# A change to a kernel

A Trainium2 kernel in raw Bass. Each change is traced through the code before it is run; then its result is given, and at the end why.

## The inputs

From the reference program:

~~~python
kernel_name = 'mk_gnn_preln_d4_gnn_r32_cd4fd2'
~~~

The reference program's inputs, by name, type and shape:

~~~text
x: float32 [3125, 64]
src: int32 [53125]
dst: int32 [53125]
edge_attr_64: float32 [53125, 64]
edge_weight: float32 [53125]
L1_gnn_W: float32 [64, 64]
L1_gnn_b: float32 [64]
L2_gnn_W_self: float32 [64, 64]
L2_gnn_W_neigh: float32 [64, 64]
L3_gnn_msg_W1: float32 [192, 128]
L3_gnn_msg_b1: float32 [128]
L3_gnn_msg_W2: float32 [128, 64]
L3_gnn_msg_b2: float32 [64]
L3_gnn_node_W1: float32 [128, 128]
L3_gnn_node_b1: float32 [128]
L3_gnn_node_W2: float32 [128, 64]
L3_gnn_node_b2: float32 [64]
L3_gnn_ln_scale: float32 [64]
L3_gnn_ln_offset: float32 [64]
~~~

## The kernel

This version passes the check below. Parts that the changes do not touch are left out, as marked.

~~~python
from contextlib import ExitStack
import concourse.bass as bass
from concourse import mybir
F32 = mybir.dt.float32
F16 = mybir.dt.float16
BF16 = mybir.dt.bfloat16
I32 = mybir.dt.int32
ALU = mybir.AluOpType
ACT = mybir.ActivationFunctionType
AX = mybir.AxisListType
N = 3125
E = 53125
D = 64
HID = 128
P = 128
NC = -(-N // P)
NPAD = NC * P
LASTN = N - (NC - 1) * P
T = -(-E // P)
FULL = E // P
TAIL = E - FULL * P
G = 4
Q = 4
IT = T // (G * Q)
ROUNDS = -(-NC // 4)
# ... lines 26 to 28 left out
W = 128
assert T == G * Q * IT
WIDE = -(-N // 16) * 16
LAST_ROWS = WIDE - (NC - 1) * P
PAIRS = T // 2
PW = 20
PC = NC * PW
PS = 8
ITB = PAIRS // PS
AW = N - 1 + PW
KC = 20
SUB, KS = 32, 6
SUBS = P // SUB
KD = SUBS * KS
TK = T + KC
# ... lines 44 to 46 left out
GW = 64
GROUPS = T // G
EARLY = 3 * 4 * P + 12
HALVES = (slice(0, 12), slice(12, NC))
PIECES = (slice(0, 7), slice(7, 13), slice(13, 19), slice(19, NC))
# ... lines 52 to 57 stand in the diff
NPASS = 7
def general_path(nc, sem, base_row, x, src, dst, edge_attr, edge_weight, w1, b1, w2s, w2n, mw1, mb1, mw2, mb2,
                 nw1, nb1, nw2, nb2, ln_scale, ln_offset, out):
    with ExitStack() as ctx:
        def sb(name, shape, dt=F32):
            return ctx.enter_context(nc.sbuf_tensor(name, shape, dt))
# ... lines 64 to 73 left out
        wcol = sb("general_wcol", [P, 4 * P])
        ident = sb("general_ident", [P, P])
# ... lines 76 to 81 left out
        w1_sb = sb("general_w1_sb", [D, D])
# ... lines 83 to 101 left out
        cur = sb("general_cur", [GP, NC, D])
        tmp = sb("general_tmp", [GP, NC, D])
        total = sb("general_total", [GP, NC, D])
        st_a = sb("general_st_a", [GP, NC])
        st_b = sb("general_st_b", [GP, NC])
# ... lines 107 to 113 left out
        acc_t = sb("general_acc_t", [D, N + W])
# ... lines 115 to 117 left out
        X = sb("general_X", [P, Q, G, 2 * D])
# ... lines 119 to 127 left out
        big = ctx.enter_context(nc.psum_tensor("general_big", [P, 4, 512], F32))
        seg = ctx.enter_context(nc.psum_tensor("general_seg", [P, 4, 512], F32))
        big_nodes = big[:, :, :].rearrange("p a b -> p (a b)")[0:GP, 0:NC * D].rearrange("p (c d) -> p c d", d=D)
# ... lines 131 to 134 left out
        gathered = [sem(f"gathered{q}") for q in range(Q)]
        idx_ready = [sem(f"idx_ready{q}") for q in range(Q)]
        onehot_ready = [sem(f"onehot_ready{q}") for q in range(Q)]
        seg_done = [sem(f"seg_done{q}") for q in range(Q)]
# ... lines 139 to 148 left out
        acc_step = sem("acc_step")
# ... lines 150 to 156 left out
        ev = sem
        def on_sync(sp):
# ... lines 159 to 186 left out
            def l3_loads(it, q, base, edges):
# ... lines 188 to 199 left out
                _, nodes = nc.values_load_multi_w_load_instructions(
# ... lines 201 to 261 left out
        def on_scalar(act):
            for free in x_t_ready + hid_ready + msg_ready:
                act.sem_inc(free, 1)
            def copy_idx(n, g, it, q):
                act.wait_ge(seg_done[q], 1 + n)
                nc.scalar.copy(idx[:, q, :], src_i[:, bass.ds(it * (Q * G) + q * G, G)]).then_inc(idx_ready[q], 1)
# ... lines 268 to 318 left out
        def on_tensor(pe):
# ... lines 320 to 367 left out
            rows = lambda q, j: X[:, q, j, 0:D]
# ... lines 369 to 407 left out
            with pe.Fori(0, IT) as it:
                for s in range(Q + 3):
# ... lines 410 to 417 left out
                    if 1 <= s <= Q:
# ... lines 419 to 425 left out
                        for j in range(G):
                            op = nc.tensor.matmul(big[:, 2 + r, j * P:(j + 1) * P], prw[:, q, j, :],
                                                  onehot_t[:, q, j * P:(j + 1) * P], start=False, stop=True,
                                                  skip_group_check=True)
# ... lines 430 to 467 left out
        def on_vector(dve):
# ... lines 469 to 471 left out
            def link(op):
                links[0] += 1
                op.then_inc(dve_chain, 1)
                dve.wait_ge(dve_chain, links[0])
            def per_node(v):
                return v[:, :].rearrange("p (c a) -> p c a", a=1).broadcast_to([GP, NC, D])
# ... lines 478 to 496 left out
            def edge_pass(n, weighted=False, acc=acc_t, rows=D, l3=False):
                with dve.Fori(0, IT) as it:
# ... lines 499 to 512 left out
                    for q in range(Q):
                        base = it * (Q * G) + q * G
                        bank = q % 2 if l3 else q
                        _, nodes = nc.values_load_multi_w_load_instructions(
# ... lines 517 to 519 left out
                        for j in range(G):
                            dve.wait_ge(acc_step, Q * G + n * T + base + j)
                            window = acc[:, bass.ds(nodes[j], W)]
# ... lines 523 to 615 left out
def dense_path(nc, sem, base_row, pair_row, x, src, dst, edge_attr, edge_weight, w1, b1, w2s, w2n, mw1, mb1, mw2, mb2,
               nw1, nb1, nw2, nb2, ln_scale, ln_offset, out):
    with ExitStack() as ctx:
        def sb(name, shape, dt=F32):
            return ctx.enter_context(nc.sbuf_tensor(name, shape, dt))
# ... lines 621 to 624 left out
        A = sb("A", [P, NC, AW], F16)
        a_words = A[:, :, :].rearrange("p s d -> p (s d)").bitcast(F32)
        carved = {"prep": 0, "l3": 0}
        def carve(phase, n):
            at = carved[phase]
# ... lines 630 to 644 left out
        wcol = sb("wcol", [P, TK])
        ident = sb("ident", [P, P])
        iota_p = sb("iota_p", [P, 1])
        iota_8 = sb("iota_8", [P, P, 8], F16)
        iota_r = sb("iota_r", [P, PC], F16)
# ... lines 650 to 652 left out
        w1_sb = sb("w1_sb", [D, D])
# ... lines 654 to 656 left out
        cur = sb("cur", [P, NC, D])
        pair = sb("pair", [P, NC * 2 * D])
        acc_mem = sb("acc_mem", [P, (8 * PC + 2 * 8 * P + 4 * TK) // 2])
        st_a = sb("st_a", [P, NC])
        st_b = sb("st_b", [P, NC])
# ... lines 662 to 664 left out
        dinv0 = sb("dinv0", [P, NC])
        dinv0sq = sb("dinv0sq", [P, NC])
# ... lines 667 to 701 stand in the diff
        hot_d = cur_h[:, 0:SUB * KD].rearrange("p (v k) -> p v k", k=KD)
        iota_d = cur_h[:, SUB * KD:2 * SUB * KD].rearrange("p (v u k) -> p v u k", u=SUBS, k=KS)
        w_near = cur_h[:, 2 * SUB * KD:2 * SUB * KD + 4 * KD].bitcast(BF16).rearrange("p (t v) -> p t v", v=4)
        w_res = src_i[:, 0:T].bitcast(F32)
        X = carve("l3", Q * G * 2 * D).rearrange("p (q j d) -> p q j d", q=Q, j=G)
        onehot3 = carve("l3", Q * G * GW).rearrange("p (q j w) -> p q j w", q=Q, j=G)
# ... lines 708 to 726 left out
        nw2_sb = carve("l3", D)
        nb2_bc = carve("l3", D)
# ... lines 729 to 734 stand in the diff
        big_nodes = big[:, :, :].rearrange("p a b -> p (a b)")[:, 0:NC * D].rearrange("p (c d) -> p c d", d=D)
        banks = [big[:, b, :] for b in range(4)] + [seg[:, b, :] for b in range(4)]
# ... lines 737 to 740 left out
        lanes_ready, hot_r_ready = sem("lanes_ready"), sem("hot_r_ready")
        window_built, window_kept = sem("window_built"), sem("window_kept")
        hot_d_ready, hot_d_used = sem("hot_d_ready"), sem("hot_d_used")
        bases_loaded = sem("bases_loaded")
        gathered = [sem(f"gathered{q}") for q in range(Q)]
        idx_ready = [sem(f"idx_ready{q}") for q in range(Q)]
        onehot_ready = [sem(f"onehot_ready{q}") for q in range(Q)]
        seg_done = [sem(f"seg_done{q}") for q in range(Q)]
# ... lines 749 to 758 left out
        acc_step = sem("acc_step")
# ... lines 760 to 764 left out
        ev = sem
        def round_nodes(n, k):
            return big[:, (n * ROUNDS + k) % 4, 0:4 * D].rearrange("p (c d) -> p c d", d=D)
        def per_node(v):
            return v[:, :].rearrange("p (c a) -> p c a", a=1).broadcast_to([P, NC, D])
        def load_nodes(eng, row, at, n, top):
            _, v = nc.values_load_multi_w_load_instructions(
                row[0:1, bass.ds(at, n)], engines=[eng.engine], min_val=0, max_val=top,
                skip_runtime_bounds_check_because="node or tile numbers, bounded where they were made")
            return v
# ... lines 775 to 800 left out
        def load_bases(act):
            act.wait_ge(pads, 4)
            for c in range(4):
                tiles = min(P, T - c * P)
# ... lines 805 to 813 left out
            nc.scalar.copy(st_d[:, 0:1], ones[:, :]).then_inc(fills, 1)
        def on_sync(sp):
            sp.wait_ge(ev("drel_t_ready"), 1)
            flat_t = drel_t.rearrange("p (c e) -> p c e", e=P)
            sp.dma_start(drel_flat[0:3 * P * P].rearrange("(c p e) -> p c e", p=P, e=P), flat_t[:, 0:3, :]).then_inc(drel_stored, 16)
# ... lines 819 to 827 stand in the diff
                         (mb1_sb, mb1.rearrange("(p a) -> p a", a=1)), (mw2_sb, mw2),
                         (nw1_ah[0:D, :], nw1[D:2 * D, :]), (nw1_ah[D:2 * D, :], nw1[0:D, :]),
# ... lines 830 to 841 left out
            def l3_loads(it, q, base, edges):
                sp.wait_ge(hid_done[q % 2], 1 + 2 * it + q // 2)
                if edges == G * P:
                    sp.dma_start(X[:, q, :, D:2 * D],
                                 edge_attr[bass.ds(base * P, G * P), :].rearrange("(j e) d -> e j d", e=P)).then_inc(edges_loaded[q], 16)
# ... lines 847 to 865 left out
            sp.dma_start(out[(NC - 1) * P:N, :], xs[0:LASTN, NC - 1, :]).then_inc(ev("out_stored"), 16)
            sp.wait_ge(ev("out_stored"), 48)
        def pad_edges(pool):
# ... lines 869 to 875 left out
            pool.memset(ident[:, :], 0.0).then_inc(ev("ident_cleared"), 1)
# ... lines 877 to 885 left out
            pool.memset(hot_l[:, 1, :, :], 0.0).then_inc(fills, 1)
        def on_gpsimd(pool):
            pool_links = [0]
            def pool_link(op):
                pool_links[0] += 1
                op.then_inc(pool_chain, 1)
# ... lines 892 to 900 stand in the diff
                            pool.indirect_dma_start(
                                out=rows[:, q, j, 0:D], out_offset=None, in_=table,
                                in_offset=bass.IndirectOffsetOnAxis(ap=idx[:, q, j:j + 1], axis=0)).then_inc(gathered[q], 16)
            def rows_summed(it, q):
                pool.wait_ge(seg_done[q], 1 + it)
# ... lines 906 to 910 left out
            pool.tensor_tensor(drel_t.rearrange("p (c e) -> p c e", e=P), dst_t.rearrange("p (c e) -> p c e", e=P),
                               group_base_f.rearrange("p (c a) -> p c a", a=1).broadcast_to([P, 4, P]),
                               ALU.subtract).then_inc(ev("drel_t_ready"), 1)
# ... lines 914 to 916 left out
            pool.tensor_tensor(total, xs[:, :, :], per_node(st_c), ALU.subtract).then_inc(ev("centred0"), 1)
# ... lines 918 to 921 left out
            pool.memset(A[:, :, N - PW:AW], 0.0).then_inc(ev("edges_cleared"), 1)
# ... lines 923 to 946 left out
        def steps(eng, stages):
            longest = max(lag for lag, _ in stages)
            peeled = -(-longest // Q)
            def one_step(it, s, first, last):
                for lag, f in stages:
                    if first <= s - lag < last:
                        f(it + (s - lag) // Q, (s - lag) % Q)
            for s in range(peeled * Q):
                one_step(0, s, 0, GROUPS)
            with eng.Fori(peeled, IT) as it:
                for s in range(Q):
                    one_step(it, s, -longest, Q)
            for s in range(longest):
                one_step(IT, s, -longest, 0)
        def copy_idx(it, q):
            nc.scalar.copy(idx[:, q, :], src_i[:, bass.ds(it * (Q * G) + q * G, G)]).then_inc(idx_ready[q], 1)
        def on_scalar(act):
# ... lines 964 to 979 left out
            def keep_windows(it, degrees):
                bases = load_nodes(act, pair_row, it * PS, PS, N - 1)
                for k in range(PS):
                    act.wait_ge(window_built, it * PS + (PS + 1 + k))
                    act.wait_ge(window_kept, it * PS + (k + 4))
                    nc.scalar.copy(A[:, :, bass.ds(bases[k], PW)],
                                   big[:, k % 4, 0:PC].rearrange("p (s d) -> p s d", d=PW)).then_inc(window_kept, 1)
                    if degrees and k == PS - 2:
                        act.wait_ge(hot_d_used, it)
                        nc.scalar.copy(deg[:, bass.ds(it - 1, 1), :], seg[:, 0:1, 0:4]).then_inc(ev("deg_kept"), 1)
# ... lines 990 to 993 left out
            nc.scalar.copy(src_i[:, :], banks[5][:, 0:TK]).then_inc(ev("src_kept"), 1)
            def copy_sums(n):
                for k in range(ROUNDS):
                    cols = min(4 * P, WIDE - 4 * k * P)
                    act.wait_ge(ev("sums_ps"), n * ROUNDS + k + 1)
                    if n * ROUNDS + k >= 2:
                        act.wait_ge(ev("sums_nodes"), n * ROUNDS + k - 1)
                    nc.scalar.copy(sums_t[:, k % 2, 0:cols], seg[:, 2 + k % 2, 0:cols]).then_inc(ev("sums_t"), 1)
# ... lines 1002 to 1004 left out
            for q in range(Q):
                copy_idx(0, q)
# ... lines 1007 to 1021 stand in the diff
                n = min(4, NC - 4 * k) * P
                act.wait_ge(ev("h_ps_L2"), k + 1)
                if k >= 2:
                    act.wait_ge(ev("turn2_used"), k - 1)
                nc.scalar.copy(turn2_ring[:, k % 2, 0:n], seg[:, k % 2, 0:n]).then_inc(ev("h_t_L2"), 1)
            for k in range(ROUNDS):
                n = min(4, NC - 4 * k) * P
                act.wait_ge(ev("h_ps_L3"), k + 1)
                nc.scalar.copy(h_t[:, 4 * k * P:4 * k * P + n], seg[D:2 * D, k % 4, 0:n]).then_inc(ev("h_t_L3"), 1)
            for k in range(ROUNDS):
                chunks = min(4, NC - 4 * k)
                act.wait_ge(ev("pr_ps"), k + 1)
                nc.scalar.copy(pr_sb[:, 4 * k:4 * k + chunks, :],
                               big[:, k % 4, 0:chunks * HID].rearrange("p (c h) -> p c h", h=HID)).then_inc(ev("pr_copied"), 1)
# ... lines 1036 to 1043 left out
            def copy_rows(it, q):
# ... lines 1045 to 1047 left out
                nc.scalar.copy(x_t[:, r, :], big[:, r, :]).then_inc(x_t_ready[r], 1)
            def hidden(it, q):
                r, k = q % 2, it * 2 + q // 2
                act.wait_ge(hid_done[r], k + 3)
                act.wait_ge(msg_done[r], k + 1)
                nc.scalar.activation(hid_t[:, r, :], big[:, 2 + r, :], ACT.Relu, bias=mb1_sb).then_inc(hid_ready[r], 1)
            def message(it, q):
# ... lines 1055 to 1063 stand in the diff
            for k in range(ROUNDS):
                n = min(4, NC - 4 * k) * P
                act.wait_ge(ev("y1_ps"), k + 1)
                if k >= 2:
                    act.wait_ge(ev("y1_used"), k - 1)
                nc.scalar.activation(y1_t[:, k % 2, 0:n], seg[:, k % 4, 0:n], ACT.Relu, bias=nb1_sb).then_inc(ev("y1_ready"), 1)
        def on_tensor(pe):
# ... lines 1071 to 1074 left out
            pe.sem_inc(window_built, PS)
# ... lines 1076 to 1126 left out
            pe.wait_ge(window_kept, PAIRS + 4)
            def dense_sums(n):
# ... lines 1129 to 1140 left out
                for k in range(ROUNDS):
# ... lines 1142 to 1144 left out
                    for s in range(NC):
                        if k == 0:
# ... lines 1147 to 1152 stand in the diff
                    if k:
                        turn_round(k - 1)
                turn_round(ROUNDS - 1)
            for n in range(3):
# ... lines 1157 to 1189 stand in the diff
            pe.wait_ge(ev("nb_ready"), 1)
            for k in range(ROUNDS + 1):
# ... lines 1192 to 1211 left out
            for k in range(ROUNDS):
# ... lines 1213 to 1215 left out
                for c in range(4 * k, min(4 * k + 4, NC)):
                    op = nc.tensor.matmul(big[:, k % 4, (c % 4) * HID:(c % 4 + 1) * HID], h_t[:, c * P:(c + 1) * P], mw1_r, start=True, stop=True)
                op.then_inc(ev("pr_ps"), 1)
            pe.wait_ge(ev("pr_copied"), ROUNDS)
            pe.wait_ge(ld_l3, 15 * 16)
# ... lines 1221 to 1227 stand in the diff
                    op = nc.tensor.transpose(big[:, r, j * P:(j + 1) * P], X[:, q, j, :], ident[:, :])
                op.then_inc(transposed[r], 1)
            def hidden_sums(it, q):
# ... lines 1231 to 1236 left out
                nc.tensor.matmul(big[:, 2 + r, :], prw[:, q, :], onehot_t[:, q, :], start=False, stop=True).then_inc(hid_done[r], 1)
            def message_sums(it, q):
# ... lines 1239 to 1242 left out
                for j in range(G):
                    op = nc.tensor.matmul(seg[:, 2 + r, j * D:(j + 1) * D], hid_t[:, r, j * P:(j + 1) * P],
                                          mw2_sb, start=False, stop=True, skip_group_check=True)
                op.then_inc(msg_done[r], 1)
# ... lines 1247 to 1260 stand in the diff
                    cols = slice(4 * k * P, 4 * k * P + n)
                    if k >= 4:
                        pe.wait_ge(ev("y1_ready"), k - 3)
                    nc.tensor.matmul(seg[:, k % 4, 0:n], nw1_ah, acc_mem[:, cols], start=True, stop=True).then_inc(ev("y1_ps"), 1)
# ... lines 1265 to 1270 left out
        def on_vector(dve):
            dve.sem_inc(acc_step, Q)
            links = [0]
            def link(op):
                links[0] += 1
                op.then_inc(dve_chain, 1)
                dve.wait_ge(dve_chain, links[0])
# ... lines 1278 to 1295 left out
            def split3(value, parts, rest):
                link(dve.tensor_copy(parts(0), value))
                link(dve.tensor_tensor(rest, value, parts(0), ALU.subtract))
                link(dve.tensor_copy(parts(1), rest))
# ... lines 1300 to 1306 stand in the diff
                        op = dve.tensor_scalar(onehot[:, q, j, :], iota_r[:, 0:GW], drel[:, bass.ds(t, 1)], wcol[:, bass.ds(t, 1)],
                                               ALU.is_equal, ALU.mult)
# ... lines 1309 to 1320 stand in the diff
                dve.tensor_scalar(onehot_t[:, q, :], drel_bc[:, q, :], iota_p[0:GW, 0:1], None, ALU.is_equal).then_inc(onehot_t_ready[q], 1)
            dve.wait_ge(ld_edges, 13 * 16)
# ... lines 1323 to 1328 left out
            dve.tensor_scalar(src_lo, raw_src, P - 1, None, ALU.bitwise_and).then_inc(ev("src_lo_ready"), 1)
            link(dve.tensor_scalar(src_hi, raw_src, 7, None, ALU.logical_shift_right))
            link(dve.scalar_tensor_tensor(key_rest, src_hi, float(PW), raw_dst, ALU.mult, ALU.add))
            dve.tensor_tensor(rows_of(key_r_t), rows_of(key_rest), per_tile(pair_base), ALU.subtract).then_inc(ev("key_r_t_ready"), 1)
            dve.wait_ge(ev("key_r_t_ready"), 1)
            link(dve.tensor_tensor(rows_of(key_rest), rows_of(raw_dst), per_tile(next_base), ALU.not_equal))
            dve.scalar_tensor_tensor(key_b_t, key_rest, float(NO_KEY), src_hi, ALU.mult, ALU.add).then_inc(ev("key_b_t_ready"), 1)
# ... lines 1336 to 1341 left out
            dve.tensor_scalar(st_c[:, :], st_a[:, :], 1.0 / D, None, ALU.mult).then_inc(ev("mean0_ready"), 1)
# ... lines 1343 to 1352 left out
            def same_as(out_, keys, lanes, wide):
                return dve.tensor_tensor(out_, keys.rearrange("p (a k) -> p a k", a=1).broadcast_to([P, lanes, wide]),
                                         iota_8[:, 0:lanes, 0:wide], ALU.is_equal)
            def window_hots(it, degrees):
                for h in range(2):
# ... lines 1358 to 1360 left out
                    for k in range(4 * h, 4 * h + 4):
# ... lines 1362 to 1365 left out
                        op.then_inc(hot_r_ready, 1)
                        if degrees and k == 2:
                            dve.wait_ge(ev("rel_ready"), it * SUBS)
                            dve.wait_ge(hot_d_used, it - 1)
                            dve.tensor_tensor(hot_d, rel.rearrange("p (a k) -> p a k", a=1).broadcast_to([P, SUB, KD]),
                                              iota_d.rearrange("p v u k -> p v (u k)"), ALU.is_equal).then_inc(hot_d_ready, 1)
# ... lines 1372 to 1385 left out
            link(dve.tensor_scalar(squared[:, 0, :], st_c[:, :], 1.0 / D, EPS, ALU.mult, ALU.add))
            link(dve.tensor_scalar(squared[:, 1, :], deg[:, :, 0], 1.0, None, ALU.max))
            link(dve.tensor_copy(rdeg[:, :], squared[:, 1, :]))
            link(dve.tensor_scalar(st_c[:, :], deg[:, :, 0], 0.0, None, ALU.is_gt))
# ... lines 1390 to 1402 stand in the diff
            link(dve.tensor_scalar(deg[:, :, 1], st_c[:, :], 1.0, None, ALU.add))
            link(dve.tensor_scalar(dinv1[:, :], deg[:, :, 1], 0.0, None, ALU.is_gt))
            link(dve.tensor_tensor(st_c[:, :], deg[:, :, 1], dinv1[:, :], ALU.mult))
            link(dve.tensor_tensor(st_c[:, :], st_c[:, :], dinv1[:, :], ALU.subtract))
# ... lines 1407 to 1409 left out
            for n in range(3):
                for k in range(ROUNDS):
                    cols = slice(4 * k, min(4 * k + 4, NC))
                    rows = slice(0, LAST_ROWS if k == ROUNDS - 1 else P)
                    wide = cols.stop - cols.start
                    sums = round_nodes(n, k)[rows, 0:wide, :]
# ... lines 1416 to 1426 left out
                    else:
                        dve.sem_inc(ev("sums_read"), 1)
                        link(dve.scalar_tensor_tensor(xs[:, cols, :], total[:, cols, :], 0.25, xs[:, cols, :], ALU.mult, ALU.add))
                        centre(cur[:, :, :], xs[:, :, :], hop, cols)
            invsqrt()
            link(dve.tensor_tensor(st_b[:, :], st_b[:, :], dinv1[:, :], ALU.mult))
            for cols in HALVES:
# ... lines 1434 to 1442 stand in the diff
                conv = cur[:, cols, :]
                link(dve.tensor_tensor(conv, big_nodes[:, cols, :], per_node(dinv1)[:, cols, :], ALU.mult))
                link(dve.tensor_tensor(conv, conv, per_feature(b1_bc[:, :])[:, cols, :], ALU.add))
                link(dve.scalar_tensor_tensor(xs[:, cols, :], conv, 0.0, xs[:, cols, :], ALU.max, ALU.add))
# ... lines 1447 to 1453 left out
            for k in range(ROUNDS):
                cols = slice(4 * k, min(4 * k + 4, NC))
                rows = slice(0, LAST_ROWS if k == ROUNDS - 1 else P)
# ... lines 1457 to 1476 left out
            link(dve.memset(mb2_sum, 0.0))
            link(dve.memset(ones_bf, 1.0))
# ... lines 1479 to 1485 stand in the diff
                dve.wait_ge(ev("y1_used"), min(2 * m + 2, ROUNDS))
                link(dve.tensor_tensor(nb[:, cols, :], big_nodes[:, cols, :], per_feature(nb2_bc)[:, cols, :], ALU.add))
                centre(cur[:, :, :], nb, scratch, cols)
                link(dve.tensor_tensor(cur[:, cols, :], cur[:, cols, :], per_feature(scale_bc)[:, cols, :], ALU.mult))
            invsqrt()
            for cols in HALVES:
                link(dve.tensor_tensor(cur[:, cols, :], cur[:, cols, :], per_node(st_b)[:, cols, :], ALU.mult))
                dve.tensor_tensor(xs[:, cols, :], xs[:, cols, :], cur[:, cols, :], ALU.add).then_inc(ev("out_ready"), 1)
        return {'load_edges': load_edges, 'load_bases': load_bases, 'pad_edges': pad_edges, 'early_done': early_done, 'sync': on_sync, 'gpsimd': on_gpsimd, 'scalar': on_scalar, 'tensor': on_tensor, 'vector': on_vector}
def build(nc, *args):
    dst = args[2]
    with ExitStack() as ctx:
# ... lines 1498 to 1503 left out
        pair_row = ctx.enter_context(nc.sbuf_tensor("pair_row", [1, PAIRS], I32))
        crowded = ctx.enter_context(nc.sbuf_tensor("crowded", [1, 1], I32))
        base_loaded, base_steps, crowded_ready = sem("base_loaded"), sem("base_steps"), sem("crowded_ready")
        with nc.sbuf_tensor("early_loads", [P, EARLY], F32), \
                nc.sbuf_tensor("tile_block", [1, T], I32) as tile_block, nc.sbuf_tensor("same", [1, 4, T], F32) as same:
# ... lines 1509 to 1512 left out
        def is_crowded(eng):
            eng.wait_ge(crowded_ready, 1)
            _, v = nc.values_load_multi_w_load_instructions(
# ... lines 1516 to 1519 left out
        def _(sp):
# ... lines 1521 to 1530 left out
        def _(pool):
# ... lines 1532 to 1538 left out
        def _(act):
# ... lines 1540 to 1546 left out
        def _(pe):
# ... lines 1548 to 1553 left out
        def _(dve):
# ... lines 1555 to 1597 left out
~~~

## The check

Each version is built for the chip and then run in the instruction-level simulator with its race detector on. The run must end, and the outputs must be finite and agree with the reference within bounds. A version can fail by a data race, a semaphore race, a deadlock, NaN or inf, wrong values, a read of memory that it has not written, or a refusal by the build. The simulator fills memory that was never written with NaN and refuses most reads of bytes that still belong to an earlier tile.

## Change 1, to the kernel above

~~~diff
--- before.py
+++ after.py
@@ -52,6 +52,14 @@
 BANKS = tuple(slice(4 * k, min(4 * k + 4, NC)) for k in range(ROUNDS))
 THR = SUBS * NC
 FILLS = 9
+IT1 = 12
+NB = (T - IT1 * Q * G) // (2 * PS)
+T1 = IT1 * Q * G
+SC = PS * PW
+SS = 16
+KEYS = 3224
+SUMS1 = Q * IT1 + PS * NB
+assert NB == IT1 + 2 and NB % 2 == 0
 assert PAIRS == PS * ITB and AW % 2 == 0 and AW >= WIDE and THR >= NC
 GP = 125
 PASS_DEG, PASS_L0, PASS_L1, PASS_L2, PASS_L3 = 0, 1, 4, 5, 6
@@ -667,35 +675,35 @@
         dinv1 = sb("dinv1", [P, NC])
         rdeg = sb("rdeg", [P, NC])
         idx = sb("idx", [P, Q, G], I32)
-        key_r, dst_c = (pair[:, k * TK:(k + 1) * TK] for k in range(2))
-        small = pair[:, 2 * TK:NC * D].bitcast(F16)
-        key_l = small[:, 0:T]
-        key_b = small[:, T:T + PAIRS]
-        hot_b = small[:, T + PAIRS:T + PAIRS + 2 * NC * 4].rearrange("p (h v k) -> p h v k", h=2, k=4)
-        rel = small[:, T + PAIRS + 2 * NC * 4:T + PAIRS + 2 * NC * 4 + KD]
-        first_row = pair[0:1, NC * D - THR:NC * D].bitcast(I32)
-        assert T + PAIRS + 2 * NC * 4 + KD <= 2 * (NC * D - 2 * TK - THR)
+        dst_c = pair[:, 0:TK]
+        w_parts = pair[:, TK:3 * TK].bitcast(BF16).rearrange("p (t v) -> p t v", v=4)
+        small = pair[:, 3 * TK:NC * D].bitcast(F16)
+        key_b = small[:, 0:PAIRS]
+        hot_b = small[:, PAIRS:PAIRS + 2 * NC * 4].rearrange("p (h v k) -> p h v k", h=2, k=4)
+        rel = small[:, PAIRS + 2 * NC * 4:PAIRS + 2 * NC * 4 + KD]
+        assert PAIRS + 2 * NC * 4 + KD <= 2 * (NC * D - 3 * TK)
+        squared, roots, roots_step = (pair[:, TK + 2 * NC * i:TK + 2 * NC * (i + 1)].rearrange("p (k c) -> p k c", k=2)
+                                      for i in range(3))
         total = pair[:, NC * D:2 * NC * D].rearrange("p (c d) -> p c d", d=D)
         hop = pair[:, 0:NC * D].rearrange("p (c d) -> p c d", d=D)
         rows1 = pair[:, 0:Q * G * D].rearrange("p (q j d) -> p q j d", q=Q, j=G)
         onehot1 = pair[:, Q * G * D:Q * G * (D + GW)].rearrange("p (q j w) -> p q j w", q=Q, j=G)
-        turn1 = pair[0:D, Q * G * (D + GW):Q * G * (D + GW) + 2 * 4 * P].rearrange("p (r e) -> p r e", r=2)
         h_nb = pair[:, :].rearrange("p (c d) -> p c d", d=2 * D)
         nb = h_nb[:, :, 0:D]
         hs = h_nb[:, :, D:2 * D]
         acc_h = acc_mem[:, :].bitcast(F16)
         hot_l_at = 8 * PC
-        w_parts_at = hot_l_at + 2 * 8 * P
         hot_r = acc_h[:, 0:hot_l_at].rearrange("p (t c) -> p t c", t=8)
-        hot_l = acc_h[:, hot_l_at:w_parts_at].rearrange("p (h v k) -> p h v k", h=2, k=8)
-        w_parts = acc_mem[:, :].bitcast(BF16)[:, w_parts_at:w_parts_at + 4 * TK].rearrange("p (t v) -> p t v", v=4)
+        keys_at = hot_l_at + 2 * 8 * P
+        hot_l = acc_h[:, hot_l_at:keys_at].rearrange("p (h v k) -> p h v k", h=2, k=8)
+        first_row = acc_mem[0:1, keys_at // 2:keys_at // 2 + THR].bitcast(I32)
+        key_r = acc_mem[:, KEYS:KEYS + TK]
+        key_l = acc_h[:, 2 * (KEYS + TK):2 * (KEYS + TK) + T]
+        assert keys_at // 2 + THR <= KEYS and N + GW <= KEYS
         half = NC * 2 * D
         x_parts = [m.bitcast(F16)[:, 0:half].rearrange("p (s k d) -> p s k d", k=2, d=D)
                    for m in (acc_mem[:, 0:half // 2], pair[:, 0:half // 2])]
         sums_t = acc_mem[:, half // 2:half // 2 + 2 * 4 * P].rearrange("p (r e) -> p r e", r=2)
-        stats_at = w_parts_at // 2
-        squared, roots, roots_step = (acc_mem[:, stats_at + 2 * NC * i:stats_at + 2 * NC * (i + 1)].rearrange("p (k c) -> p k c", k=2)
-                                      for i in range(3))
         acc_t = acc_mem[0:D, :]
         h_t = acc_mem[D:2 * D, 0:NPAD]
         cur_h = cur[:, :, :].rearrange("p c d -> p (c d)").bitcast(F16)
@@ -729,6 +737,21 @@
         scale_bc = carve("l3", D)
         offset_bc = carve("l3", D)
         turn2_ring = acc_mem[:, 0:2 * 4 * P].rearrange("p (r e) -> p r e", r=2)
+        spilled_words = a_words[:, SS * AW // 2:]
+        spill = nc.dram_tensor("spilled_adjacency", [P, NC - SS, AW], F16, kind="Internal").ap()
+        place = [0]
+        def carve1(n):
+            at = place[0]
+            place[0] = at + n
+            assert at + n <= (NC - SS) * AW // 2
+            return spilled_words[:, at:at + n]
+        stage1 = carve1(2 * NC * SC).rearrange("p (b s c) -> p b s c", b=2, s=NC)
+        lanes1 = carve1(4 * P).bitcast(F16).rearrange("p (v k) -> p v k", k=8)
+        hot_l1 = carve1(2 * 2 * 4 * P).bitcast(F16).rearrange("p (h m v k) -> p h m v k", h=2, m=2, k=8)
+        hot_r1 = carve1(8 * PC // 2).bitcast(BF16).rearrange("p (t c) -> p t c", t=8)
+        scale1 = carve1(T)
+        mantissa = carve1(T)
+        mantissa_hi, mantissa_lo = (carve1(T // 2).bitcast(F16) for _ in range(2))
         scratch = a_words[:, NC * AW // 2 - NC * D:NC * AW // 2].rearrange("p (c d) -> p c d", d=D)
         big = ctx.enter_context(nc.psum_tensor("big", [P, 4, 512], F32))
         seg = ctx.enter_context(nc.psum_tensor("seg", [P, 4, 512], F32))
@@ -819,9 +842,16 @@
             sp.dma_start(drel_flat[3 * P * P:T * P].rearrange("(p e) -> p e", e=P), flat_t[0:T - 3 * P, 3, :]).then_inc(drel_stored, 16)
             sp.wait_ge(fills, FILLS)
             sp.dma_start(pr_table[NPAD:NPAD + GW, :], ident[0:GW, :]).then_inc(ev("pr_stored"), 16)
+            sp.wait_ge(window_kept, PAIRS + 4)
+            sp.dma_start(spill, A[:, SS:NC, :]).then_inc(ev("spilled"), 16)
             for k, cols in enumerate(HALVES):
                 sp.wait_ge(table_ready, k + 1)
                 sp.dma_start(table_nodes[:, cols, :], cur[:, cols, :]).then_inc(table_stored, 16)
+            sp.wait_ge(ev("applied"), NB)
+            sp.wait_ge(ev("spilled"), 16)
+            for k in range(ROUNDS):
+                cols = slice(4 * k * P, min(4 * (k + 1) * P, WIDE))
+                sp.dma_start(A[:, SS:NC, cols], spill[:, :, cols]).then_inc(ev("reloaded"), 16)
             sp.wait_ge(ev("adjacency_over"), 1)
             sp.dma_start(mw1_r, mw1[D:2 * D, :]).then_inc(ev("mw1_r_loaded"), 16)
             for a, b in ((mw1_se[0:D, :], mw1[0:D, :]), (mw1_se[D:2 * D, :], mw1[2 * D:3 * D, :]),
@@ -892,9 +922,9 @@
                 pool.wait_ge(pool_chain, pool_links[0])
             def gathers(g, rows, slot_free):
                 pool.wait_ge(table_stored, 32 * (g + 1))
-                with pool.Fori(0, IT) as it:
+                with pool.Fori(0, (IT1, IT)[g]) as it:
                     for q in range(Q):
-                        pool.wait_ge(idx_ready[q], g * IT + it + 1)
+                        pool.wait_ge(idx_ready[q], g * IT1 + it + 1)
                         slot_free(it, q)
                         pool.sem_inc(gathers_begun, 1)
                         for j in range(G):
@@ -1007,15 +1037,34 @@
             for k in range(ROUNDS):
                 n = min(4, NC - 4 * k) * P
                 act.wait_ge(ev("conv1_ps"), k + 1)
-                if k >= 2:
-                    act.wait_ge(ev("turn1_used"), k - 1)
-                nc.scalar.copy(turn1[:, k % 2, 0:n], seg[0:D, k % 2, 0:n]).then_inc(ev("conv1_t"), 1)
-            with act.Fori(1, IT) as it:
-                for q in range(Q):
-                    act.wait_ge(seg_done[q], 1 + it)
-                    copy_idx(it, q)
+                nc.scalar.copy(acc_t[:, 4 * k * P:4 * k * P + n], seg[0:D, k % 2, 0:n]).then_inc(ev("conv1_t"), 1)
+            def next_idx1(it, q):
+                act.wait_ge(seg_done[q], 1 + it)
+                copy_idx(it, q)
+            def keep_block(b, buf, more):
+                if not (isinstance(b, int) and b < 2):
+                    act.wait_ge(ev("applied"), b - 1)
+                for k in range(PS):
+                    act.wait_ge(window_built, b * PS + (ITB * PS + PS + 1 + k))
+                    nc.scalar.copy(stage1[:, buf, :, k * PW:(k + 1) * PW],
+                                   big[:, k % 4, 0:PC].rearrange("p (s d) -> p s d", d=PW)).then_inc(window_kept, 1)
+                    if k % 2:
+                        more(b, k // 2)
+            def idx_behind(b, q):
+                if q:
+                    if not (isinstance(b, int) and (b < 2 or b - 1 >= IT1)):
+                        next_idx1(b - 1, q - 1)
+                elif not (isinstance(b, int) and b < 3):
+                    next_idx1(b - 2, Q - 1)
+            for b in range(4):
+                keep_block(b, b % 2, idx_behind)
+            with act.Fori(2, NB // 2 - 1) as bb:
+                for u in range(2):
+                    keep_block(bb * 2 + u, u, idx_behind)
+            for b in range(NB - 2, NB):
+                keep_block(b, b % 2, idx_behind)
             for q in range(Q):
-                act.wait_ge(seg_done[q], 1 + IT)
+                act.wait_ge(seg_done[q], 1 + IT1)
                 copy_idx(0, q)
             copy_sums(3)
             for k in range(ROUNDS):
@@ -1055,9 +1104,9 @@
                 r, k = q % 2, it * 2 + q // 2
                 act.wait_ge(msg_done[r], k + 2)
                 if q >= 2:
-                    act.wait_ge(seg_done[q - 2], 2 + IT + it)
+                    act.wait_ge(seg_done[q - 2], 2 + IT1 + it)
                 else:
-                    act.wait_ge(seg_done[q + 2], 1 + IT + it)
+                    act.wait_ge(seg_done[q + 2], 1 + IT1 + it)
                 nc.scalar.activation(msg[:, r, :, :], seg[:, 2 + r, 0:G * D].rearrange("p (j d) -> p j d", d=D),
                                      ACT.Relu).then_inc(msg_ready[r], 1)
             steps(act, [(0, next_idx), (3, copy_rows), (4, hidden), (5, message)])
@@ -1147,6 +1196,8 @@
                             for i, piece in enumerate(pieces):
                                 if s == piece.start:
                                     pe.wait_ge(ev("parts_ready"), earlier + i + 1)
+                        if n == 3 and s == SS:
+                            pe.wait_ge(ev("reloaded"), 16 * (k + 1))
                         op = nc.tensor.matmul(seg[:, 2 + k % 2, 0:cols], parts[:, s, :, :], A[:, s, 4 * k * P:4 * k * P + cols],
                                               start=(s == 0), stop=(s == NC - 1))
                     op.then_inc(ev("sums_ps"), 1)
@@ -1157,33 +1208,60 @@
                 dense_sums(n)
             pe.wait_ge(ev("conv1_in"), 1)
             pe.wait_ge(ev("src_kept"), 1)
-            for k in range(ROUNDS + 1):
-                if k < ROUNDS:
-                    if k >= 2:
-                        pe.wait_ge(ev("conv1_t"), k - 1)
-                    for c in range(4 * k, min(4 * k + 4, NC)):
-                        op = nc.tensor.transpose(seg[0:D, k % 2, (c % 4) * P:(c % 4 + 1) * P], cur[:, c, :], ident[:, :])
-                    op.then_inc(ev("conv1_ps"), 1)
-                if k >= 1:
-                    pe.wait_ge(ev("conv1_t"), k)
-                    for c in range(4 * k - 4, min(4 * k, NC)):
-                        op = nc.tensor.matmul(big_nodes[:, c, :], turn1[:, (k - 1) % 2, (c % 4) * P:(c % 4 + 1) * P], w1_sb[:, :],
-                                              start=(c % 8 == 0), stop=True, skip_group_check=True)
-                    op.then_inc(ev("turn1_used"), 1)
-            pe.wait_ge(ev("turn1_used"), ROUNDS)
-            with pe.Fori(0, IT) as it:
-                for q in range(Q):
-                    pe.wait_ge(gathered[q], (it + 1) * (16 * G))
-                    pe.wait_ge(onehot_ready[q], it + 1)
-                    pe.wait_ge(acc_step, it * Q + q + 1)
-                    for j in range(G):
-                        op = nc.tensor.matmul(seg[0:D, q, 0:GW], rows1[:, q, j, :], onehot1[:, q, j, :],
-                                              start=(j == 0), stop=(j == G - 1))
-                    op.then_inc(seg_done[q], 1)
-            pe.wait_ge(acc_step, Q + GROUPS)
+            for k in range(ROUNDS):
+                if k >= 2:
+                    pe.wait_ge(ev("conv1_t"), k - 1)
+                for c in range(4 * k, min(4 * k + 4, NC)):
+                    op = nc.tensor.transpose(seg[0:D, k % 2, (c % 4) * P:(c % 4 + 1) * P], cur[:, c, :], ident[:, :])
+                op.then_inc(ev("conv1_ps"), 1)
+            pe.wait_ge(ev("conv1_t"), ROUNDS)
+            def weigh_pairs(b, q):
+                it = b + ITB
+                for k in (2 * q, 2 * q + 1):
+                    h = k // 4
+                    if k % 4 == 0:
+                        pe.wait_ge(lanes_ready, it * 2 + (h + 1))
+                    pe.wait_ge(hot_r_ready, it * PS + (k + 1))
+                    pe.wait_ge(window_kept, it * PS + (k + 1))
+                    for j in range(2):
+                        for m in range(2):
+                            op = nc.tensor.matmul(big[:, k % 4, 0:PC], hot_l1[:, h, m, :, (2 * k + j) % 8], hot_r1[:, 2 * (k % 4) + j, :],
+                                                  start=(j == 0 and m == 0), stop=(j == 1 and m == 1))
+                    op.then_inc(window_built, 1)
+            def apply_block(b, buf, q):
+                if q == 0:
+                    pe.wait_ge(window_kept, (b + ITB) * PS + (PS + 4))
+                    if not (isinstance(b, int) and b == 0):
+                        pe.wait_ge(acc_step, b * 12 - 11)
+                for s in range(PIECES[q].start, PIECES[q].stop):
+                    op = nc.tensor.matmul(seg[0:D, 2 + buf, 0:SC], cur[:, s, :], stage1[:, buf, s, :],
+                                          start=(s == 0), stop=(s == NC - 1))
+                if q == Q - 1:
+                    op.then_inc(ev("applied"), 1)
+            def group_sums(it, q):
+                pe.wait_ge(gathered[q], (it + 1) * (16 * G))
+                pe.wait_ge(onehot_ready[q], it + 1)
+                pe.wait_ge(acc_step, it * 12 + (1 + (2, 3, 8, 13)[q]))
+                for j in range(G):
+                    op = nc.tensor.matmul(seg[0:D, q % 2, 0:GW], rows1[:, q, j, :], onehot1[:, q, j, :],
+                                          start=(j == 0), stop=(j == G - 1))
+                op.then_inc(seg_done[q], 1)
+            for q in range(Q):
+                weigh_pairs(0, q)
+            for q in range(Q):
+                weigh_pairs(1, q)
+                apply_block(0, 0, q)
+            with pe.Fori(1, NB // 2) as bb:
+                for u in range(2):
+                    for q in range(Q):
+                        weigh_pairs(bb * 2 + u, q)
+                        apply_block(bb * 2 + (u - 1), (u + 1) % 2, q)
+                        group_sums(bb * 2 + (u - 2), q)
+            for q in range(Q):
+                apply_block(NB - 1, (NB - 1) % 2, q)
+            pe.wait_ge(acc_step, Q + SUMS1)
             for c in range(NC):
-                op = nc.tensor.matmul(big_nodes[:, c, :], acc_t[:, c * P:(c + 1) * P], w1_sb[:, :], start=False, stop=True,
-                                      skip_group_check=True)
+                op = nc.tensor.matmul(big_nodes[:, c, :], acc_t[:, c * P:(c + 1) * P], w1_sb[:, :], start=True, stop=True)
                 if c % 8 == 7 or c == NC - 1:
                     op.then_inc(ev("conv1_out"), 1)
             dense_sums(3)
@@ -1221,7 +1299,7 @@
             pe.wait_ge(ev("mb2_ready"), 1)
             def turn_rows(it, q):
                 r, k = q % 2, it * 2 + q // 2
-                pe.wait_ge(gathered[q], (it + (IT + 1)) * (16 * G))
+                pe.wait_ge(gathered[q], (it + (IT1 + 1)) * (16 * G))
                 pe.wait_ge(edges_loaded[q], (it + 1) * 16)
                 pe.wait_ge(x_t_ready[r], k + 1)
                 for j in range(G):
@@ -1247,14 +1325,14 @@
             def window_sums(it, q):
                 r, k = q % 2, it * 2 + q // 2
                 pe.wait_ge(msg_ready[r], k + 2)
-                pe.wait_ge(onehot_ready[q], it + (IT + 1))
-                pe.wait_ge(acc_step, it * Q + (Q + GROUPS + q - 1))
+                pe.wait_ge(onehot_ready[q], it + (IT1 + 1))
+                pe.wait_ge(acc_step, it * Q + (Q + SUMS1 + q - 1))
                 for j in range(G):
                     op = nc.tensor.matmul(seg[0:D, r, 0:GW], msg[:, r, j, :], onehot3[:, q, j, :],
                                           start=(j == 0), stop=(j == G - 1))
                 op.then_inc(seg_done[q], 1)
             steps(pe, [(0, turn_rows), (1, hidden_sums), (2, message_sums), (3, window_sums)])
-            pe.wait_ge(acc_step, Q + 2 * GROUPS)
+            pe.wait_ge(acc_step, Q + SUMS1 + GROUPS)
             for k in range(ROUNDS + 1):
                 if k < ROUNDS:
                     n = min(4, NC - 4 * k) * P
@@ -1300,7 +1378,7 @@
                 link(dve.tensor_tensor(rest, rest, parts(1), ALU.subtract))
                 link(dve.tensor_copy(parts(2), rest))
             def one_hots(n, onehot, weighted, it, q):
-                dve.wait_ge(seg_done[q], it + (1 + n * IT))
+                dve.wait_ge(seg_done[q], it + (1 + n * IT1))
                 for j in range(G):
                     t = it * (Q * G) + (q * G + j)
                     if weighted:
@@ -1309,12 +1387,53 @@
                     else:
                         op = dve.tensor_scalar(onehot[:, q, j, :], iota_r[:, 0:GW], drel[:, bass.ds(t, 1)], None, ALU.is_equal)
                 op.then_inc(onehot_ready[q], 1)
-            def add_window(n, bank, it, q):
+            def add_window(n, bank, it, q, steps_done):
                 node = load_nodes(dve, base_row, it * (Q * G) + q * G, 1, N - 1)[0]
-                dve.wait_ge(seg_done[q], it + (2 + n * IT))
-                dve.wait_ge(acc_step, it * Q + (Q + n * GROUPS + q))
+                dve.wait_ge(seg_done[q], it + (2 + n * IT1))
+                dve.wait_ge(acc_step, steps_done)
                 window = acc_t[:, bass.ds(node, GW)]
                 dve.tensor_tensor(window, window, seg[0:D, bank, 0:GW], ALU.add).then_inc(acc_step, 1)
+            def weighted_lanes(b, h):
+                it = b + ITB
+                tiles = bass.ds(b * (2 * PS) + (T1 + 8 * h), 8)
+                dve.wait_ge(window_built, it * PS + (5 + 4 * h))
+                same_as(lanes1, key_l[:, tiles], P, 8).then_inc(ev("lanes_plain"), 1)
+                dve.wait_ge(ev("lanes_plain"), b * 2 + (h + 1))
+                for m, part in enumerate((mantissa_hi, mantissa_lo)):
+                    op = dve.tensor_tensor(hot_l1[:, h, m, :, :], lanes1,
+                                           part[:, tiles].rearrange("p (a k) -> p a k", a=1).broadcast_to([P, P, 8]), ALU.mult)
+                op.then_inc(lanes_ready, 1)
+            def weighted_hots(b, q):
+                it = b + ITB
+                for k in (2 * q, 2 * q + 1):
+                    dve.wait_ge(window_built, it * PS + (k + 5))
+                    for j in range(2):
+                        t = b * (2 * PS) + (T1 + 2 * k + j)
+                        op = dve.tensor_scalar(hot_r1[:, 2 * (k % 4) + j, :], iota_r[:, :], key_r[:, bass.ds(t, 1)],
+                                               scale1[:, bass.ds(t, 1)], ALU.is_equal, ALU.mult)
+                    op.then_inc(hot_r_ready, 1)
+            def add_pairs(b, buf, half, steps_done):
+                nodes = load_nodes(dve, pair_row, b * PS + (T1 // 2 + 4 * half), 4, N - 1)
+                dve.wait_ge(ev("applied"), b + 1)
+                for i in range(4):
+                    k = 4 * half + i
+                    dve.wait_ge(acc_step, steps_done + i)
+                    window = acc_t[:, bass.ds(nodes[i], PW)]
+                    dve.tensor_tensor(window, window, seg[0:D, 2 + buf, k * PW:(k + 1) * PW], ALU.add).then_inc(acc_step, 1)
+            def block_step(b, buf, hots, rows, sums, added):
+                for q in range(Q):
+                    if hots and q % 2 == 0:
+                        weighted_lanes(b, q // 2)
+                    if hots:
+                        weighted_hots(b, q)
+                    if rows:
+                        one_hots(0, onehot1, True, b - 2, q)
+                    at = b * 12 - 23 + (0, 1, 2, 7)[q]
+                    if sums(q):
+                        group = (b - 2, q - 3) if q == 3 else (b - 3, q + 1)
+                        add_window(0, group[1] % 2, group[0], group[1], at)
+                    if added and q >= 2:
+                        add_pairs(b - 2, buf, q - 2, at + (1 if hots or q == 2 else 0))
             def receivers(it, q):
                 dve.wait_ge(hid_done[q % 2], 1 + 2 * it + q // 2)
                 dve.wait_ge(drel_loaded[q], (it + 1) * 16)
@@ -1390,13 +1509,13 @@
             invsqrt(roots, squared, roots_step)
             link(dve.tensor_tensor(dinv0[:, :], roots[:, 1, :], st_c[:, :], ALU.mult))
             link(dve.tensor_tensor(st_b[:, :], roots[:, 0, :], dinv0[:, :], ALU.mult))
+            link(dve.tensor_copy(st_a[:, :], roots[:, 0, :]))
             dve.wait_ge(window_built, PAIRS + PS)
             for cols in PIECES:
                 link(dve.scalar_tensor_tensor(cur[:, cols, :], total[:, cols, :], 0.0, per_node(st_b)[:, cols, :], ALU.max, ALU.mult))
                 split_features(0, cur[:, cols, :], hop[:, cols, :], cols)
                 dve.sem_inc(ev("parts_ready"), 1)
-            link(dve.tensor_copy(st_b[:, :], roots[:, 0, :]))
-            link(dve.scalar_tensor_tensor(total, total, 0.0, per_node(st_b), ALU.max, ALU.mult))
+            link(dve.scalar_tensor_tensor(total, total, 0.0, per_node(st_a), ALU.max, ALU.mult))
             link(dve.tensor_tensor(dinv0sq[:, :], dinv0[:, :], dinv0[:, :], ALU.mult))
             link(dve.reciprocal(rdeg[:, :], rdeg[:, :]))
             link(dve.tensor_reduce(st_c[:, :], deg[:, :, 1:4], AX.X, ALU.add))
@@ -1434,9 +1553,27 @@
                 dve.scalar_tensor_tensor(cur[:, cols, :], cur[:, cols, :], 0.0, per_node(st_b)[:, cols, :],
                                          ALU.max, ALU.mult).then_inc(table_ready, 1)
             dve.wait_ge(table_ready, 2)
-            link(dve.memset(acc_t, 0.0))
             dve.sem_inc(ev("conv1_in"), 1)
-            steps(dve, [(0, lambda it, q: one_hots(0, onehot1, True, it, q)), (4, lambda it, q: add_window(0, q, it, q))])
+            dve.wait_ge(ev("spilled"), 16)
+            dve.wait_ge(ev("sums_ps"), 3 * ROUNDS)
+            weights = wcol[:, 0:T].bitcast(I32)
+            dve.tensor_scalar(scale1.bitcast(I32), weights, -(1 << 23), None, ALU.bitwise_and)
+            link(dve.tensor_scalar(mantissa.bitcast(I32), weights, (1 << 23) - 1, 137 << 23, ALU.bitwise_and, ALU.bitwise_or))
+            link(dve.tensor_scalar(scale1, scale1, 1.0 / 1024, None, ALU.mult))
+            link(dve.tensor_copy(mantissa_hi, mantissa))
+            link(dve.tensor_tensor(mantissa_lo, mantissa, mantissa_hi, ALU.subtract))
+            no, yes = (lambda q: False), (lambda q: True)
+            for b in range(2):
+                block_step(b, b % 2, True, False, no, False)
+            dve.wait_ge(ev("conv1_t"), ROUNDS)
+            block_step(2, 0, True, True, lambda q: q == 3, True)
+            block_step(3, 1, True, True, yes, True)
+            with dve.Fori(2, NB // 2) as bb:
+                for u in range(2):
+                    block_step(bb * 2 + u, u, True, True, yes, True)
+            block_step(NB, 0, False, False, lambda q: q < 3, True)
+            for half in range(2):
+                add_pairs(NB - 1, 1, half, (NB + 1) * 12 - 23 - 1 + 4 * half)
             dve.wait_ge(table_stored, 32)
             for m, cols in enumerate(bank_cols):
                 dve.wait_ge(ev("conv1_out"), m + 1)
@@ -1479,7 +1616,7 @@
             for k in range(3):
                 link(dve.tensor_copy(mb2_sum[32 * k:32 * k + 1, :], mb2_parts[32 * k:32 * k + 1, k, :]))
             dve.sem_inc(ev("mb2_ready"), 1)
-            steps(dve, [(0, receivers), (0, lambda it, q: one_hots(1, onehot3, False, it, q)), (4, lambda it, q: add_window(1, q % 2, it, q))])
+            steps(dve, [(0, receivers), (0, lambda it, q: one_hots(1, onehot3, False, it, q)), (4, lambda it, q: add_window(1, q % 2, it, q, it * Q + (Q + SUMS1 + q)))])
             link(dve.tensor_tensor(xs[:, :, :], xs[:, :, :], hs, ALU.add))
             link(dve.tensor_tensor(xs[:, :, :], xs[:, :, :], per_feature(offset_bc), ALU.add))
             for m, cols in enumerate(bank_cols):
~~~

### Trace

1. The diff, hunk by hunk.
- Constants: IT1=12, T1=192, NB=(416−192)/16=14, SC=160, SS=16, SUMS1=48+112=160.
- Views: `dst_c`, `w_parts`, `small` and `squared/roots` now lie in `pair`; `first_row`, `key_r` and `key_l` lie in `acc_mem`; `turn1` goes.
- Carving from `A[:, 16:25]`: `stage1`, `lanes1`, `hot_l1`, `hot_r1`, `scale1`, mantissas; DRAM tensor `spill`.
- Sync: spill DMA, then seven reload DMAs on `reloaded`.
- Pool: layer 1 gathers run 12 trips.
- Scalar: `conv1_t` copies go to `acc_t`; new `keep_block` and `idx_behind`; counts use IT1.
- Tensor: `reloaded` waits; `weigh_pairs`, `apply_block`, `group_sums`; one final matmul per chunk.
- Vector: weighted hots, `add_pairs`, `block_step`; `st_a` holds the root; later counts use IT1 and SUMS1.

2. Do the views fit? `acc_mem` has (4000+2048+1744)/2=3896 words. `keys_at`=6048, so `first_row` is words 3024 to 3124, `key_r` 3224 to 3660, `key_l` 3660 to 3868. `acc_t` windows reach 3124+64=3188, `sums_t` ends at 2624, `x_parts[0]` at 1600. So the keys outlive the dense hops. In `pair`, `small` starts at 1308 and needs 432 of 584 halves. `hop` now covers `roots`, and `link(dve.tensor_copy(st_a[:, :], roots[:, 0, :]))` precedes the first `hop` write. Closed.

3. Does the carve fit? 8000+512+2048+2000+416+416+208+208=13808 words of 9·3144/2=14148. Closed.

4. Are the first writes into the spilled part safe? Vector waits `spilled` 16 and `sums_ps` 21, so the spill DMA has read and all three dense hops have finished with A. Scalar's `stage1` write follows `window_built`, which follows `hot_r_ready`. Closed.

5. Arithmetic. The weight's sign and exponent become `scale1` over 1024, exact in bf16. The mantissa lies in 1024 to 2048 and splits into two fp16 parts. A zero weight gives scale 0. The stream ops are bitwise on int32, which the Trainium skill describes as raw bits. `scale1`'s first write is unlinked, but the linked mantissa op follows it on Vector's strict FIFO before `scale1` is read. Closed.

6. Window counters. After the preparation `window_built`=8+208=216 and `window_kept`=212 (PE's wait `PAIRS + 4`). b=0: PE waits `window_kept` 209+k; k=0..3 pass, k=4 needs 213, the first new copy. Vector waits 213+k on `window_built`; k=4 needs 217, window 0 read. `keep_block` waits 217+k. Lanes for h=0 at block b need 8b+213, five windows of block b−1, at least the four readers. Closed.

7. Is `acc_step` exact? It starts at 4. Block step 2: half 0 of block 0 waits 4, reaches 8; group (0,0) waits 8; half 1 waits 9, reaches 13. Step 3: 13, 14, 15, half 16 to 20, 20, half 21 to 25. Step 13 ends at 145. Step 14: 145, 146, 147, half 148 to 152, half at 152 to 156. The last two halves wait 156 and 160 and reach 164 = Q+SUMS1. Closed.

8. Are the seg banks free? `group_sums` waits 12it+3, 4, 9, 14. Group (it−1,2) is added at step it+2, q=1, leaving 12it+3; (it−1,3) leaves 12it+4; (it,0) leaves 12it+9; (it,1) leaves 12it+14. All equal. `apply_block` waits 12b−11, the end of step b, which adds block b−2 from the same bank. Closed.

9. Is there a cycle? PE block B, `group_sums(B-2, 3)` needs Vector's step B+1, q=0 add. Before it stand lanes (8(B+1)+213: windows 0 to 4 of B), hots (windows 4, 5) and `one_hots(B-1, 0)` (group (B−2,0)), all already issued by PE. Scalar in block B: `next_idx1(B-2, 3)` needs group (B−3,3), from PE block B−1; `next_idx1(B-1, 0)` needs group (B−2,0), before PE's k=4. Last block 13: step 14 has no hots and adds (11,1). No cycle. Index copies cover it=1..11 for each q, and q waits 13 afterwards.

10. `acc_t` starts as the transposed `cur`, the own term; Vector waits `conv1_t` 7 before adding. The last `apply_block` waits `window_kept` 332, all copies out of `big`, before `big_nodes` is written. Each chunk's `start=True` clears bits, not finished data. Closed.

11. Reload. Sync waits `applied` 14; PE's apply reads of `stage1`, and transitively the hots and Scalar's copies, are done. Then
`sp.dma_start(A[:, SS:NC, cols], spill[:, :, cols]).then_inc(ev("reloaded"), 16)`
runs seven times with no wait between. The reader is
`pe.wait_ge(ev("reloaded"), 16 * (k + 1))` at s=16 of round k. Does 16 mean that piece 0 has landed? Seven DMAs are in flight on one semaphore, each adding 16 single increments from up to 16 engines. On the Trainium skill's DMA page, completion is not FIFO per issuing engine, and with two DMAs sharing a semaphore a wait for 16·(k+1) can pass early, filled by the later DMA's increments. For k=0, 15 increments of piece 0 and one of piece 1 give 16 while part of `A[:, 16:25, 0:512]` is still stage data. Only 112, round 6's value, proves all seven.

12. Does another line close it? The PE waits before it, such as `acc_step` 164, `parts_ready` and `sums_t`, do not concern the reload. Sync has no wait between the pieces. `table_stored` is waited at 32, `out_stored` at 48 and `gathered[q]` at 64 per trip: full sums. The new waits at 16 to 96 are partial sums, so different increments can meet them.

13. Weighing. Counters, banks, space and views agree. The one open place is the `reloaded` wait in `dense_sums(3)`: it is structural, whatever the timing, and the simulated values may still come out right if pieces land in order. The forecast is a semaphore race there; the residual doubt is whether the detector takes one queue's DMAs as ordered.

Verdict before the run: it fails with a semaphore race (chance of passing: 35 in 100).

### Result

The version failed with a semaphore race.

~~~text
SemaphoreRace: PE (I-5072) waits for semaphore $184 reloaded >= 16, which can be met by SP (I-475) (incremented it to 16) and also by SP (I-481) (incremented it to 112): on hardware the wait may pass after either.
~~~

## Trying a fix

Steps 11 and 12 found this fault. I-475 is the first reload DMA, which brings `reloaded` to 16; I-481 is the seventh, 112; I-5072 is the round 0 wait on PE. Sync must wait for each full sum before issuing the next piece, which needs no new semaphore.

~~~diff
--- before.py
+++ after.py
@@ -852,4 +852,6 @@
             for k in range(ROUNDS):
                 cols = slice(4 * k * P, min(4 * (k + 1) * P, WIDE))
+                if k:
+                    sp.wait_ge(ev("reloaded"), 16 * k)
                 sp.dma_start(A[:, SS:NC, cols], spill[:, :, cols]).then_inc(ev("reloaded"), 16)
             sp.wait_ge(ev("adjacency_over"), 1)
~~~

Piece k is issued only after `reloaded` holds 16 * k, so its increments come after all that PE's wait for 16 * k counts, and each wait proves whole pieces. Only DMA completions feed Sync's new waits, so no cycle arises; counts and space stay. `spilled` has a single DMA, and the other new counters come from one engine each. The remaining risk is a fault that this message hid, in the block pipeline or its values. Chance of passing: 84 in 100.

The patched version passed the check.

The pass confirms that a full sum of `reloaded` before the next piece closes the fault at the six waits for 16 to 96 (round 6's wait for 112 was already a full sum), though the patched version was not run on a chip. The patch cures it but adds more order than needed: pieces write disjoint columns, and their reload DMAs can no longer overlap. Spill, carve and block pipeline are kept; no run tested those hunks alone. The printed lines show no second place to mend.

## Why change 1 failed

An increment that a wait did not count is safe when it is ordered after the wait, or after the increments that the wait counted. The failing version gave neither order to the later pieces. The ground for it is the Trainium skill's DMA page: engines finish independently, and completion is not FIFO per issuing engine.

Before the change `A` stayed in place and was never reloaded, so no such wait was needed. A chip would be exposed too: PE could read columns of `A[:, 16:25, 0:512]` still holding the block pipeline's working data, giving wrong sums.

The trace in hindsight. The forecast was right, and by the true cause. Step 11 decided it, with step 12 showing that no other wait closes it.

One figure in step 10 is false: the last `apply_block`, at b=13, waits for `window_kept` at (13+26)·8+12 = 324, not 332. The step's conclusion stands, because 324 = 212+14·8 counts every copy out of `big`.

Recounted and holding: 13808 of 14148 words, `acc_step` reaching 164, and NB=14. Step 9's argument is by order of printed lines.

The result settles the doubt in step 13: the detector does not take the increments of one queue's DMAs on this shared semaphore as ordered. The patched version keeps the counters, banks and space of steps 2 to 10 unchanged, and in its run the check found no second fault behind the first.

To carry over. When a change splits a transfer into several DMAs issued without waits between them, check whether any consumer waits for less than the full total on their shared semaphore; such a partial count does not say which piece has landed.
